# A change to a kernel

A Trainium2 kernel in raw Bass. Each change is traced through the code before it is run; then its result is given, and at the end why.

## The inputs

From the reference program:

~~~python
kernel_name = 'mk_decoder_postln_d4_seqx_r8_75f9c5'
~~~

The reference program's inputs, by name, type and shape:

~~~text
x: float32 [4, 256, 256]
ctx_1024: float32 [4, 256, 128]
mask_BxS2_bf1: bool [4, 256]
L0_attn_w_attn: float32 [768, 256]
L0_attn_b_attn: float32 [768]
L0_attn_w_proj: float32 [256, 256]
L0_attn_b_proj: float32 [256]
L0_xattn_in_proj_w: float32 [256, 128]
L0_xattn_conv_w: float32 [256, 4]
L0_xattn_conv_b: float32 [256]
L0_xattn_x_proj_w: float32 [40, 256]
L0_xattn_dt_proj_w: float32 [256, 8]
L0_xattn_dt_proj_b: float32 [256]
L0_xattn_A_log: float32 [256, 16]
L0_xattn_D: float32 [256]
L0_ffn_wg: float32 [256, 8]
L0_ffn_W: float32 [8, 256, 256]
L0_ffn_b: float32 [8, 256]
L1_attn_Wq: float32 [256, 2048]
L1_attn_bq: float32 [2048]
L1_attn_Wk: float32 [256, 128]
L1_attn_bk: float32 [128]
L1_attn_Wv: float32 [256, 128]
L1_attn_bv: float32 [128]
L1_attn_Wo: float32 [2048, 256]
L1_attn_bo: float32 [256]
L1_xattn_in_proj_w: float32 [256, 128]
L1_xattn_conv_w: float32 [256, 1, 4]
L1_xattn_conv_b: float32 [256]
L1_xattn_x_proj_w: float32 [40, 256]
L1_xattn_dt_proj_w: float32 [256, 8]
L1_xattn_dt_proj_b: float32 [256]
L1_xattn_A_log: float32 [256, 16]
L1_xattn_D: float32 [256]
L1_ffn_w_norm: float32 [256]
L1_ffn_w_gv: float32 [2048, 256]
L1_ffn_w_out: float32 [256, 1024]
L2_attn_Wqkv: float32 [256, 768]
L2_attn_Wproj: float32 [256, 256]
L2_attn_lambda_q1: float32 [8]
L2_attn_lambda_k1: float32 [8]
L2_attn_lambda_q2: float32 [8]
L2_attn_lambda_k2: float32 [8]
L2_xattn_Wq: float32 [256, 2048]
L2_xattn_Wk: float32 [128, 2048]
L2_xattn_Wv: float32 [128, 2048]
L2_xattn_Wo: float32 [2048, 256]
L2_xattn_gq: float32 [128]
L2_xattn_gk: float32 [128]
L2_ffn_Wq: float32 [256, 512]
L2_ffn_keys: float32 [4, 128, 2, 64]
L2_ffn_e_down: float32 [2048, 256]
L2_ffn_e_up: float32 [2048, 256]
L3_attn_Wq: float32 [256, 2048]
L3_attn_bq: float32 [2048]
L3_attn_Wk: float32 [256, 128]
L3_attn_bk: float32 [128]
L3_attn_Wv: float32 [256, 128]
L3_attn_bv: float32 [128]
L3_attn_Wo: float32 [2048, 256]
L3_attn_bo: float32 [256]
L3_xattn_Wq: float32 [256, 2048]
L3_xattn_Wk: float32 [128, 1024]
L3_xattn_Wv: float32 [128, 1024]
L3_xattn_Wo: float32 [2048, 256]
L3_ffn_in_gamma: float32 [256]
L3_ffn_in_beta: float32 [256]
L3_ffn_agg_w: float32 [256, 256]
L3_ffn_agg_b: float32 [256]
L3_ffn_pn_gamma: float32 [256]
L3_ffn_pn_beta: float32 [256]
L3_ffn_d1_w: float32 [256, 1024]
L3_ffn_d1_b: float32 [1024]
L3_ffn_d2_w: float32 [1024, 256]
L3_ffn_d2_b: float32 [256]
L3_ffn_bc_w: float32 [256, 256]
L3_ffn_bc_b: float32 [256]
L3_ffn_gate_w: float32 [256, 256]
L3_ffn_gate_b: float32 [256]
L3_ffn_out_gamma: float32 [256]
L3_ffn_out_beta: float32 [256]
~~~

## The kernel

This version passes the check below. Parts that the changes do not touch are left out, as marked.

~~~python
from contextlib import ExitStack, contextmanager
import numpy as np
import concourse.bass as bass
from concourse import mybir
F32 = mybir.dt.float32
BF16 = mybir.dt.bfloat16
U8 = mybir.dt.uint8
ALU = mybir.AluOpType
ACT = mybir.ActivationFunctionType
AX = mybir.AxisListType
P = 128
SEQS = 4
SEQ = 256
TOKENS = SEQS * SEQ
TILES = TOKENS // P
D = 256
CH = D // P
DC = 128
EPS = 1e-5
MASKED = -1e30
ROUND = 1.5 * 2.0 ** 23
# ... lines 22 to 28 stand in the diff
    def mark(self, ins):
        ins.then_inc(self.sem, 1)
        self.n += 1
    def join(self, eng):
        eng.wait_ge(self.sem, self.n if self.base is None else self.base + self.n)
    def link(self, eng, ins):
        self.mark(ins)
        self.join(eng)
    @contextmanager
    def loop(self, eng, count, per):
        start = self.n
        with eng.Fori(0, count) as i:
            self.base, self.n = i * per + start, 0
            yield i
            assert self.n == per, f"the body has {self.n} links, not {per}"
        self.base, self.n = None, start + count * per
class Arena:
    def __init__(self, tensor, words):
        self.tensor, self.words, self.at = tensor, words, 0
    def reset(self):
        self.at = 0
    def take(self, *shape, parts=P, dtype=F32):
        n = int(np.prod(shape))
        words = (n + 1) // 2 if dtype == BF16 else n
        words += words % 2
        assert self.at + words <= self.words, (self.at, words, self.words)
        ap = self.tensor[0:parts, self.at:self.at + words]
        self.at += words
        if dtype == BF16:
            ap = ap.bitcast(BF16)[:, 0:n]
        else:
            ap = ap[:, 0:n]
        if len(shape) == 2:
            return ap.rearrange("p (a b) -> p a b", a=shape[0])
        if len(shape) == 3:
            return ap.rearrange("p (a b c) -> p a b c", a=shape[0], b=shape[1])
        if len(shape) == 4:
            return ap.rearrange("p (a b c d) -> p a b c d", a=shape[0], b=shape[1], c=shape[2])
        return ap
def bcast(ap, axis, n):
    shape = list(ap.shape)
    return ap.unsqueeze(axis).broadcast_to(shape[:axis] + [n] + shape[axis:])
class Env:
    def __init__(self, nc, dram, ctx):
        self.nc, self.dram, self.ctx = nc, dram, ctx
        self.x_tok = self.sb("x_tok", [P, TILES, D])
        self.x_feat = self.sb("x_feat", [P, CH, TOKENS])
        self.ctx_feat = self.sb("ctx_feat", [P, TOKENS])
        self.ident = self.sb("ident", [P, P])
        self.ident_bf = self.sb("ident_bf", [P, P], BF16)
        self.causal_bf = self.sb("causal_bf", [P, 2 * P], BF16)
        self.ones = self.sb("ones", [P, P])
        self.ones_bf = self.sb("ones_bf", [1, P], BF16)
        self.neg_half = self.sb("neg_half", [P, 32])
        self.banks = ctx.enter_context(nc.psum_tensor("banks", [P, 8, BANK], F32))
        self.bank = [self.banks[:, i, :] for i in range(8)]
        self.arenas = [Arena(self.sb(f"arena{i}", [P, 9728]), 9728) for i in range(2)]
        self.big = Arena(self.sb("big", [P, 27648]), 27648)
# ... lines 87 to 94 left out
        self.consts_made = s("consts_made")
# ... lines 96 to 100 left out
        for k in range(SEM_SETS):
            self.sets.append([ctx.enter_context(nc.semaphore(f"set{k}_{n}")) for n in range(SET_SIZE)])
    def sb(self, name, shape, dtype=F32):
        return self.ctx.enter_context(self.nc.sbuf_tensor(name, shape, dtype))
    def sem(self, name):
        if self.set is None:
            return self.ctx.enter_context(self.nc.semaphore(name))
# ... lines 108 to 111 left out
    def renew_set(self, sp, l):
        if l >= SEM_SETS:
            sp.wait_ge(self.xt_ready, 4 * (l - 1))
            first = self.sets[l % SEM_SETS][0].num
            sp.sem_clear(range(first, first + SET_SIZE)).then_inc(self.renewed, 1)
    def wait_set(self, eng, l):
        if SEM_SETS <= l < len(LAYERS):
            eng.wait_ge(self.renewed, l - SEM_SETS + 1)
    def y_bank(self, tile):
        return self.bank[tile // 2][:, (tile % 2) * D:(tile % 2) * D + D]
    def wait_x_tok(self, eng, l):
        eng.wait_ge(*((self.x_ready, TILES * l) if l else (self.x_loaded, 48)))
    def wait_x_feat(self, eng, l):
        eng.wait_ge(*((self.xt_ready, 4 * l) if l else (self.x_loaded, 48)))
class LayerNorm:
    def __init__(self, e, l):
        self.e, self.l = e, l
    def vector(self, dve):
        e, nc, l = self.e, self.e.nc, self.l
        ch = e.dve_chain
        def normalise(pair):
            dve.wait_ge(e.rstd_ready, 4 * l + pair + 1)
            for t in (2 * pair, 2 * pair + 1):
                nc.vector.tensor_scalar(e.x_tok[:, t, :], e.x_tok[:, t, :], e.ln_mean_var[:, t, 0:1],
                                        e.ln_rstd[:, t:t + 1], ALU.subtract, ALU.mult).then_inc(e.x_ready, 1)
        for pair in range(TILES // 2):
            ts = slice(2 * pair, 2 * pair + 2)
# ... lines 139 to 146 left out
            nc.vector.tensor_scalar(e.ln_var_eps[:, ts], e.ln_mean_var[:, ts, 1], EPS, None, ALU.add).then_inc(e.var_ready, 1)
# ... lines 148 to 150 left out
    def gpsimd(self, pool):
        e, l = self.e, self.l
        if l == 0:
            pool.wait_ge(e.consts_made, 1)
        for pair in range(TILES // 2):
            ts = slice(2 * pair, 2 * pair + 2)
            pool.wait_ge(e.var_ready, 4 * l + pair + 1)
            e.nc.gpsimd.tensor_tensor(e.ln_rstd[:, ts], e.ln_var_eps[:, ts], e.neg_half[:, 0:2], ALU.pow).then_inc(e.rstd_ready, 1)
    def tensor(self, pe):
        e, nc, l = self.e, self.e.nc, self.l
        for pair in range(TILES // 2):
            pe.wait_ge(e.x_ready, TILES * l + 2 * pair + 2)
            for half in range(2):
                for c in range(CH):
                    last = nc.tensor.transpose(e.bank[4 + pair][:, c * D + half * P:c * D + half * P + P],
                                               e.x_tok[:, 2 * pair + half, c * P:(c + 1) * P], e.ident[:])
            last.then_inc(e.xt_psum, 1)
    def scalar(self, act):
        e, nc, l = self.e, self.e.nc, self.l
        for pair in range(TILES // 2):
            act.wait_ge(e.xt_psum, 4 * l + pair + 1)
            nc.scalar.activation(e.x_feat[:, :, pair * D:(pair + 1) * D],
                                 e.bank[4 + pair][:].rearrange("p (c t) -> p c t", c=CH), ACT.Copy).then_inc(e.xt_ready, 1)
# ... lines 174 to 209 stand in the diff
            self.lam_exp = a.take(2)
# ... lines 211 to 361 stand in the diff
                                               self.att_out[:, 2 * pair + half, c * P:(c + 1) * P], e.ident[:])
            last.then_inc(self.att_t_psum, 1)
        for t in range(TILES):
            if t % 2 == 0:
                pe.wait_ge(self.att_t_ready, t // 2 + 1)
            for c in range(CH):
                last = mm(e.y_bank(t), self.att_t[:, c, t * P:(t + 1) * P], self.proj_w[:, c, :], start=(c == 0), stop=(c == CH - 1))
# ... lines 369 to 447 stand in the diff
        e, nc, G = self.e, self.e.nc, self.groups
        B, a = e.bank, self.e.nc.scalar.activation
# ... lines 450 to 488 stand in the diff
BC = 2 * STATES
LOG1P = [float(v) for v in np.polynomial.chebyshev.Chebyshev.interpolate(
    lambda y: np.log1p(y) / y, 8, domain=[0, 1]).convert(kind=np.polynomial.Polynomial).coef]
class StateSpace:
    def __init__(self, e, l, arena, name):
        self.e, self.l, self.name = e, l, name
        a, big = arena, e.big
        a.reset(), big.reset()
        self.in_w = a.take(2 * P)
        self.small = a.take(CH, TAPS + 3)
        self.a_log = a.take(CH, STATES)
        self.a_neg = a.take(CH, STATES)
        self.xp_w = a.take(CH, 3 * BC + RANK)
        self.dt_w = a.take(D)
        self.dt_low = a.take(TOKENS)
        self.pick = a.take(BC, P, dtype=BF16)
        self.pick_rows = a.take(BC)
        self.zero_bf = a.take(BANK, dtype=BF16)
        self.parts = a.take(TOKENS, dtype=BF16)
        self.mid = a.take(TOKENS, dtype=BF16)
        self.low = a.take(TOKENS, dtype=BF16)
# ... lines 510 to 541 left out
    def sync(self, sp):
# ... lines 543 to 545 left out
        for dst, src in ((self.in_w, d[n + "_in_w"]), (self.small, d[n + "_small"]), (self.a_log, d[n + "_a_log"]),
                         (self.xp_w, d[n + "_xp_w"]), (self.dt_w[3 * BC:3 * BC + RANK, :], d[n + "_dt_w"]),
                         (self.pick_rows[0:3 * BC, :], d["pick_rows"])):
            sp.dma_start(dst, src).then_inc(self.s_loaded, 16)
    def tensor(self, pe):
        e, nc, B = self.e, self.e.nc, self.e.bank
# ... lines 552 to 557 left out
        for half in range(2):
            cols = slice(half * BANK, (half + 1) * BANK)
# ... lines 560 to 563 left out
        rows = slice(3 * BC, 3 * BC + RANK)
# ... lines 565 to 578 left out
        def add_up(k):
            for q in range(4):
                last = nc.tensor.matmul(B[4 + q][:], e.ident[:], self.out[k][:, q * BANK:(q + 1) * BANK], start=False, stop=False,
                                        skip_group_check=True)
            last.then_inc(self.s_out_summed, 1)
        pe.sem_inc(self.s_out_summed, 1)
# ... lines 585 to 604 left out
    def vector(self, dve):
        e, nc, B, ch = self.e, self.e.nc, self.e.bank, self.e.dve_chain
# ... lines 607 to 612 left out
        for j in range(CH):
            dve.wait_ge(self.s_padded, 2 * j + 2)
            acc = self.u[:, j, :].rearrange("p (b t) -> p b t", b=SEQS)
            for k in range(TAPS):
                src, tap = self.padded[:, j, :, k:k + SEQ], self.small[:, j, k:k + 1]
                ins = v.tensor_scalar(acc, src, tap, None, ALU.mult) if k == 0 else v.scalar_tensor_tensor(acc, src, tap, acc, ALU.mult, ALU.add)
                if k == TAPS - 1:
                    ins.then_inc(self.s_conved, 1)
                else:
                    ch.link(dve, ins)
        for half in range(2):
            cols = slice(half * BANK, (half + 1) * BANK)
            dve.wait_ge(self.s_dbl_psum, half + 1)
            rows = slice(3 * BC, 3 * BC + RANK)
            ins = v.tensor_copy(self.dt_low[rows, cols], B[half][rows, :])
            if half:
                ins.then_inc(self.s_dbl_read, 1)
        for half in range(2):
            cols, n = slice(half * BANK, (half + 1) * BANK), 3 * BC
# ... lines 632 to 636 left out
            ins = v.tensor_copy(self.parts[2 * BC:n, cols], self.low[2 * BC:n, cols])
            ins.then_inc(self.s_dbl_read, 1) if half else ch.mark(ins)
# ... lines 639 to 646 left out
        dve.sem_inc(self.s_b_read, 1)
        dve.sem_inc(self.s_scanned, 1)
        drive = self.drive.rearrange("p (j t) -> p j t", j=CH)
        with dve.Fori(0, STATES // 2) as i:
            for k in range(2):
# ... lines 652 to 654 left out
                for h in range(2):
                    cols = slice(h * BANK, (h + 1) * BANK)
# ... lines 657 to 663 left out
        for j in range(CH):
            for half in range(2):
                cols = slice(half * BANK, (half + 1) * BANK)
# ... lines 667 to 670 left out
        for j in range(CH):
            ins = v.tensor_tensor(self.du[:, j, :].rearrange("p (b t) -> p b t", b=SEQS), self.delta[:, j, :].rearrange("p (b t) -> p b t", b=SEQS),
                                  gate[:, j], ALU.mult)
            ch.mark(ins) if j == 0 else ins.then_inc(self.s_gated, 1)
    def scalar(self, act):
        e, nc, B, ch = self.e, self.e.nc, self.e.bank, self.e.act_chain
# ... lines 677 to 680 left out
        for j in range(CH):
            for half in range(2):
                act.wait_ge(self.s_in_psum, 2 * j + half + 1)
                a(self.padded[:, j, 2 * half:2 * half + 2, TAPS - 1:], B[4 + 2 * j + half][:].rearrange("p (b t) -> p b t", b=2), ACT.Copy).then_inc(self.s_padded, 1)
        ch.mark(a(self.gate, e.x_tok[:], ACT.Silu))
        for j in range(CH):
            act.wait_ge(self.s_conved, j + 1)
            a(self.u[:, j, :], self.u[:, j, :], ACT.Silu, bias=self.small[:, j, TAPS:TAPS + 1]).then_inc(self.s_u, 1)
        ch.link(act, nc.scalar.mul(self.a_neg, self.a_neg, -1.0))
        for j in range(CH):
            bias = self.small[:, j, TAPS + 1:TAPS + 2]
            for half in range(2):
                act.wait_ge(self.s_dt_psum, 2 * j + half + 1)
                cols = slice(half * BANK, (half + 1) * BANK)
                src = B[4 + 2 * j + half][:]
                ch.mark(a(self.du[:, j, cols], src, ACT.Relu, bias=bias))
                a(self.tiny[:, j, cols], src, ACT.Abs, bias=bias).then_inc(self.s_dt_act, 1)
        for j in range(CH):
            for half in range(2):
                act.wait_ge(self.s_dt_act, 2 * j + half + 1)
                cols = slice(half * BANK, (half + 1) * BANK)
                a(self.tiny[:, j, cols], self.tiny[:, j, cols], ACT.Exp, scale=-1.0).then_inc(self.s_delta, 1)
# ... lines 703 to 705 left out
        act.sem_inc(self.s_c_read, 1)
# ... lines 707 to 717 left out
    def gpsimd(self, pool):
# ... lines 719 to 724 left out
        with pool.Fori(0, STATES // 2) as i:
            for k in range(2):
# ... lines 727 to 729 left out
                self.e.nc.gpsimd.tensor_tensor(halves(self.out[k]), halves(self.state[k]), bcast(self.c_all[k], 1, CH), ALU.mult).then_inc(self.s_outed, 1)
DH = 128
class WideHeads:
    def __init__(self, e, l, arena, name, heads, kv, scale, mask=False, wo_heads=16, aside=None):
        self.e, self.l, self.name, self.heads, self.kv, self.scale, self.mask = e, l, name, heads, kv, scale, mask
        self.aside = aside
        self.unroll = {"shared": 2, "pair": 4, "each": 2}[kv] if heads > 1 else 1
        self.bias = kv == "shared"
        a, big = arena, e.big
# ... lines 739 to 743 left out
        self.probs, self.probs_t = a.take(2, 2, SEQ), a.take(2, 2, SEQ)
        self.neg_max, self.sums, self.inv = a.take(2, 2), a.take(2, 2), a.take(2, 2)
# ... lines 746 to 762 left out
        self.w_loaded = s(name + "_w_loaded")
# ... lines 764 to 766 left out
        self.proj_psum, self.proj_read, self.scored = s(name + "_proj_psum"), s(name + "_proj_read"), s(name + "_scored")
        self.maxed, self.exped, self.divided = s(name + "_maxed"), s(name + "_exped"), s(name + "_divided")
        self.turned, self.turn_read = s(name + "_turned"), s(name + "_turn_read")
        self.summed, self.out_read = s(name + "_summed"), s(name + "_out_read")
        self.prepared = s(name + "_prepared")
# ... lines 772 to 785 left out
    def place(self, i, r, take=None):
# ... lines 787 to 792 left out
    def parts(self, r, b, last):
# ... lines 794 to 802 left out
    def iterations(self, eng, body, chain=None, per=0):
# ... lines 804 to 808 left out
    def sync(self, sp):
# ... lines 810 to 812 left out
        loads = [(self.wo, d[n + "_wo"])]
# ... lines 814 to 820 left out
        for dst, src in loads:
            sp.dma_start(dst, src).then_inc(self.w_loaded, 16)
        def load_q(par, head):
            src = d[n + "_q_w"][bass.ds(head, 1)].rearrange("h p c f -> p (h c) f")
            sp.dma_start(self.q_w[:, par], src).then_inc(self.q_loaded[par], 16)
# ... lines 826 to 852 left out
        e, nc, B = self.e, self.e.nc, self.e.bank
        mm = nc.tensor.matmul
# ... lines 855 to 860 left out
        def produce(i, r, takes, first=None):
# ... lines 862 to 898 left out
        def score(i, u):
            b, r = u % 4, u // 4
            if b == 0:
                pe.wait_ge(self.proj_read, self.place(i, r) + 2 * (len(self.takes(r % self.unroll)) - (self.kv == "each")))
            ps, q, k = B[2 + u % 2], self.q[:, r % 2], self.k[:, self.kv_parity(r)]
            for h in range(2):
                last = mm(ps[:, h * SEQ:(h + 1) * SEQ], q[:, b * SEQ + h * P:b * SEQ + (h + 1) * P], k[:, b * SEQ:(b + 1) * SEQ],
                          start=True, stop=not self.mask)
                if self.mask:
                    last = mm(ps[:, h * SEQ:(h + 1) * SEQ], e.ones_bf[0:1, :], self.mask_row[0:1, b * SEQ:(b + 1) * SEQ], start=False, stop=True)
            last.then_inc(self.scored, 1)
# ... lines 910 to 947 left out
        e, nc, B, ch = self.e, self.e.nc, self.e.bank, self.e.dve_chain
# ... lines 949 to 968 left out
        def row_max(i, u):
            n = 4 * self.unroll * i + u
            dve.wait_ge(self.scored, n + 1)
            dst = self.raw_max[:, u % 2, :] if self.kv == "each" else self.neg_max[:, u % 2, :]
            ins = v.tensor_reduce(dst, B[2 + u % 2][:].rearrange("p (h k) -> p h k", h=2), AX.X, ALU.max, negate=True)
            if self.kv == "each":
                ch.link(dve, ins)
                b, r = u % 4, u // 4
                if b == 0:
                    dve.wait_ge(self.q_rooted, self.unroll * i + r + 1)
                ins = v.tensor_tensor(self.neg_max[:, u % 2, :], self.raw_max[:, u % 2, :], self.q_rs[:, r % 2, 2 * b:2 * b + 2], ALU.mult)
            ins.then_inc(self.maxed, 1)
# ... lines 981 to 1009 left out
        e, nc, B = self.e, self.e.nc, self.e.bank
# ... lines 1011 to 1013 left out
        def read(i, r, takes, first=None):
# ... lines 1015 to 1101 left out
        a, big = arena, e.big
        a.reset(), big.reset()
        self.wg = a.take(CH, EXPERTS)
        self.bias = a.take(D, parts=EXPERTS)
# ... lines 1106 to 1111 left out
        self.loaded, self.w_loaded, self.logit_psum = s(name + "_loaded"), s(name + "_w_loaded"), s(name + "_logit_psum")
        self.centred, self.exped, self.coef_ready = s(name + "_centred"), s(name + "_exped"), s(name + "_coef_ready")
# ... lines 1114 to 1119 left out
        for dst, src in ((self.wg, d[n + "_wg"]), (self.bias, d[n + "_b"]), (self.rank, d[n + "_rank"].partition_broadcast(P))):
# ... lines 1121 to 1123 left out
        e, nc, B, mm = self.e, self.e.nc, self.e.bank, self.e.nc.tensor.matmul
# ... lines 1125 to 1139 left out
        for half in range(2):
# ... lines 1141 to 1151 left out
        e, nc, B, ch, v = self.e, self.e.nc, self.e.bank, self.e.dve_chain, self.e.nc.vector
# ... lines 1153 to 1184 left out
        for half in range(2):
# ... lines 1186 to 1206 left out
        e, ch, v = self.e, self.e.dve_chain, self.e.nc.vector
# ... lines 1208 to 1219 left out
        a, big = arena, e.big
# ... lines 1221 to 1225 left out
        self.sq = a.take(TILES)
        self.ms, self.rs = a.take(TILES), a.take(TILES)
# ... lines 1228 to 1235 left out
        self.zero = big.take(BANK, dtype=BF16)
# ... lines 1237 to 1243 left out
        self.squared, self.rooted, self.x_q_ready = s(name + "_squared"), s(name + "_rooted"), s(name + "_x_q_ready")
# ... lines 1245 to 1247 left out
        self.out_psum, self.out_read = s(name + "_out_psum"), s(name + "_out_read")
# ... lines 1249 to 1252 left out
        for dst, src in ((self.gv_f, d[n + "_gv"]), (self.out_f, d[n + "_out"]), (self.w_norm, d[n + "_norm"].partition_broadcast(P))):
            sp.dma_start(dst, src).then_inc(self.loaded, 16)
    def tensor(self, pe):
        e, nc, B, mm = self.e, self.e.nc, self.e.bank, self.e.nc.tensor.matmul
# ... lines 1257 to 1263 left out
        for pair in range(4):
# ... lines 1265 to 1297 left out
        for pair in range(4):
# ... lines 1299 to 1304 left out
        e, nc, B, ch, v = self.e, self.e.nc, self.e.bank, self.e.dve_chain, self.e.nc.vector
# ... lines 1306 to 1327 left out
        ch.link(dve, v.tensor_reduce(self.amax, self.norm, AX.X, ALU.max, apply_absolute_value=True))
# ... lines 1329 to 1335 left out
        for pair in range(4):
# ... lines 1337 to 1361 left out
        e, nc, B, ch, a = self.e, self.e.nc, self.e.bank, self.e.act_chain, self.e.nc.scalar.activation
# ... lines 1363 to 1387 left out
        a, big = arena, e.big
# ... lines 1389 to 1418 left out
        for dst, src in ((self.q_w, d[n + "_q_w"]), (self.keys, d[n + "_keys"]), (self.up, d[n + "_up"])):
# ... lines 1420 to 1424 left out
        e, nc, B, mm = self.e, self.e.nc, self.e.bank, self.e.nc.tensor.matmul
# ... lines 1426 to 1477 left out
        e, nc, B, ch, v = self.e, self.e.nc, self.e.bank, self.e.dve_chain, self.e.nc.vector
# ... lines 1479 to 1512 left out
        e, B, a = self.e, self.e.bank, self.e.nc.scalar.activation
# ... lines 1514 to 1530 left out
        e, ch, tt = self.e, self.e.pool_chain, self.e.nc.gpsimd.tensor_tensor
        e.wait_x_feat(pool, self.l)
        last = self.weight[:, PK_EXPERTS - 1:PK_EXPERTS]
# ... lines 1534 to 1549 left out
THOUGHT_STEPS = 4
# ... lines 1551 to 1555 left out
        a, big = arena, e.big
# ... lines 1557 to 1560 left out
        self.rows = a.take(4, D, parts=1)
        self.small_gains = a.take(4, D, parts=SEQS)
        self.pick = a.take(SEQS, P, parts=SEQS)
        self.zero = a.take(BANK, dtype=BF16)
        self.thought, self.normed, self.spread_in = (a.take(D, parts=SEQS) for _ in range(3))
# ... lines 1566 to 1573 left out
        self.loaded, self.prepared, self.gate_psum, self.gate_ready = s(name + "_loaded"), s(name + "_prepared"), s(name + "_gate_psum"), s(name + "_gate_ready")
# ... lines 1575 to 1583 left out
        for dst, src in ((self.gate_w, d[n + "_gate_w"]), (self.rows, d[n + "_rows"]), (self.small_gains, d[n + "_small_gains"].unsqueeze(0).broadcast_to([SEQS, 4, D])),
                         (self.agg_w, d[n + "_agg_w"]), (self.bc_w, d[n + "_bc_w"]), (self.gains, d[n + "_gains"].partition_broadcast(P)),
                         (self.d1_b, d[n + "_d1_b"]), (self.pick, d["pick_seq"])):
# ... lines 1587 to 1589 left out
        for dst, src in ((self.d1_w, d[n + "_d1_w"]), (self.d2_w, d[n + "_d2_w"])):
# ... lines 1591 to 1878 left out
~~~

## The check

Each version is built for the chip and then run in the instruction-level simulator with its race detector on. The run must end, and the outputs must be finite and agree with the reference within bounds. A version can fail by a data race, a semaphore race, a deadlock, NaN or inf, wrong values, a read of memory that it has not written, or a refusal by the build. The simulator fills memory that was never written with NaN and refuses most reads of bytes that still belong to an earlier tile.

## Change 1, to the kernel above

~~~diff
--- before.py
+++ after.py
@@ -22,7 +22,7 @@
 BANK = 512
 LAYERS = range(12)
 LANES, LANES_AT = 16, 2
-SEM_SETS, SET_SIZE = 4, 26
+SEM_SETS, SET_SIZE = 4, 32
 class Chain:
     def __init__(self, sem):
         self.sem, self.n, self.base = sem, 0, None
@@ -174,36 +174,37 @@
     def sync(self, sp):
         pass
 class SmallHeads:
-    SLOTS = 3
     def __init__(self, e, l, arena, name, groups, width, scale, diff):
         self.e, self.l, self.name = e, l, name
         self.groups, self.width, self.scale, self.diff = groups, width, scale, diff
+        self.per_block, self.units = 32 // width, 4 * groups
         a, big = arena, e.big
         a.reset(), big.reset()
         self.qk_w = a.take(groups, 2, CH, P)
         self.v_w = a.take(CH, D)
         self.proj_w = a.take(CH, D)
-        self.qk_b = a.take(groups, 2)
-        self.row_one = a.take(1)
-        self.inv = a.take(4, 8)
-        self.probs_t = a.take(self.SLOTS, 2, 4 * P)
+        self.probs_t = a.take(2, 4, 4 * P)
+        self.compact_w = self.probs_t.rearrange("p u j t -> p (u j t)")[:, 0:8 * P].rearrange("p (k s c f) -> p k s c f", k=2, s=2, c=CH)
+        self.inv = a.take(2, 32)
         if not diff:
+            self.qk_b = a.take(2, 2)
             self.v_b = a.take(D)
             self.proj_b = a.take(D)
         self.q = big.take(groups, TOKENS)
         self.k = big.take(groups, TOKENS)
         q_words = self.q.rearrange("p g t -> p (g t)")
+        k_words = self.k.rearrange("p g t -> p (g t)")
         self.v = big.take(TILES, 16, 32)
-        self.att = big.take(TILES, 64 * groups)
-        self.max_cols = big.take(2, TILES, P)
-        self.out_t = big.take(2, SEQ)
-        spare = iter(range(0, 4))
-        part = lambda: q_words[:, (n := next(spare)) * CH * TOKENS:(n + 1) * CH * TOKENS]
-        self.att_t = part().rearrange("p (c t) -> p c t", c=CH)
+        self.stage = big.take(2, 2, TOKENS)
+        self.out_first = big.take(TOKENS)
+        self.max_cols = big.take(2, 4, TILES)
+        self.max_rows = big.take(groups, P, parts=32)
+        self.att = k_words[:, 0:TILES * 64 * groups].rearrange("p (t d) -> p t d", t=TILES)
+        self.att_t = q_words[:, (groups - 2) * TOKENS:groups * TOKENS].rearrange("p (c t) -> p c t", c=CH)
         self.att_out = self.att
         if diff:
-            self.att_out = part().rearrange("p (t d) -> p t d", t=TILES)
-            self.sq = part().rearrange("p (n d) -> p n d", d=16)
+            self.att_out = k_words[:, 4096:6144].rearrange("p (t d) -> p t d", t=TILES)
+            self.sq = k_words[:, 6144:8192].rearrange("p (n d) -> p n d", d=16)
             self.lam_in = a.take(4, width)
             self.lam_prod = a.take(2, width)
             self.lam_dot = a.take(2)
@@ -211,151 +212,148 @@
             self.lam = a.take(1)
             self.ms = a.take(TILES * 16)
             self.rms = a.take(TILES * 16)
-        self.n_loads = 16 * (4 if diff else 6)
+        self.n_loads = 16 * (4 if diff else 5 + 4 * groups)
         s = e.sem
         self.w_loaded, self.prepared = s(name + "_w_loaded"), s(name + "_prepared")
+        self.k_cleared = s(name + "_k_cleared")
         self.cleared, self.x_biased = s(name + "_cleared"), s(name + "_x_biased")
         self.v_psum, self.v_ready = s(name + "_v_psum"), s(name + "_v_ready")
-        self.proj_psum, self.proj_read = s(name + "_proj_psum"), s(name + "_proj_read")
+        self.proj_psum, self.staged = s(name + "_proj_psum"), s(name + "_staged")
+        self.moved = [s(f"{name}_moved{b}") for b in range(2)]
         self.scored, self.maxed = s(name + "_scored"), s(name + "_maxed")
-        self.max_psum, self.max_read = s(name + "_max_psum"), s(name + "_max_read")
+        self.max_psum, self.max_read, self.rows_moved = s(name + "_max_psum"), s(name + "_max_read"), s(name + "_rows_moved")
         self.scored_t, self.exped, self.masked = s(name + "_scored_t"), s(name + "_exped"), s(name + "_masked")
         self.summed, self.sum_read = s(name + "_summed"), s(name + "_sum_read")
-        self.out_psum, self.out_read = s(name + "_out_psum"), s(name + "_out_read")
+        self.turned, self.normed = s(name + "_turned"), s(name + "_normed")
         self.att_t_psum, self.att_t_ready = s(name + "_att_t_psum"), s(name + "_att_t_ready")
         if diff:
             self.lam_dots, self.lam_exps = s(name + "_lam_dots"), s(name + "_lam_exps")
+            self.diffed, self.squared = s(name + "_diffed"), s(name + "_squared")
             self.msq, self.rooted, self.att_ready = s(name + "_msq"), s(name + "_rooted"), s(name + "_att_ready")
     def sync(self, sp):
-        e, l, d, n = self.e, self.l, self.e.dram, self.name
+        e, l, d, n, w = self.e, self.l, self.e.dram, self.name, self.width
         if l >= 2:
             sp.wait_ge(e.xt_ready, 4 * (l - 1))
-        loads = [(self.v_w, d[n + "_v_w"]), (self.qk_w, d[n + "_qk_w"].rearrange("g p s c f -> p g s c f")), (self.proj_w, d[n + "_proj_w"])]
+        loads = [(self.qk_w, d[n + "_qk_w"].rearrange("g p s c f -> p g s c f")), (self.v_w, d[n + "_v_w"]), (self.proj_w, d[n + "_proj_w"])]
         if not self.diff:
-            loads += [(self.qk_b, d[n + "_qk_b"]), (self.v_b, d[n + "_v_b"].rearrange("a b -> (a b)").partition_broadcast(P)),
+            loads += [(self.v_b, d[n + "_v_b"].rearrange("a b -> (a b)").partition_broadcast(P)),
                       (self.proj_b, d[n + "_proj_b"].rearrange("a b -> (a b)").partition_broadcast(P))]
+            for g in range(self.groups):
+                blk, at = divmod(g, self.per_block)
+                for j in range(4):
+                    row = (4 * at + j) * w
+                    loads += [(self.qk_b[row:row + w, blk, :], d[n + "_qk_b"][32 * j:32 * j + w, g, :])]
         else:
             loads += [(self.lam_in, d[n + "_lam"].partition_broadcast(P))]
         for dst, src in loads:
             sp.dma_start(dst, src).then_inc(self.w_loaded, 16)
+        e.wait_x_feat(sp, l)
+        sp.wait_ge(e.consts_made, 1)
+        sp.wait_ge(self.k_cleared, 1)
+        for j in range(4):
+            row = 32 * j + w
+            sp.dma_start(self.k[row:row + 1].rearrange("o g t -> o (g t)"), e.ones[0:TILES * self.groups, :]).then_inc(self.moved[0], 16)
+        for blk in range(2):
+            for s in range(2):
+                sp.wait_ge(self.staged, 4 * blk + 2 * s + 2)
+                sp.wait_ge(self.cleared, 1)
+                for at in range(self.per_block):
+                    for j in range(4):
+                        row = (4 * at + j) * w
+                        dst = (self.k if s else self.q)[32 * j:32 * j + w, blk * self.per_block + at, :]
+                        sp.dma_start(dst, self.stage[row:row + w, s, blk, :]).then_inc(self.moved[blk], 16)
+        for g in range(self.groups):
+            sp.wait_ge(self.max_read, g + 1)
+            for j in range(4):
+                row = 32 * j + w
+                sp.dma_start(self.q[row:row + 1, g, :], self.max_rows[8 * j:8 * j + 8, g, :]).then_inc(self.rows_moved, 16)
     def rows(self, j):
-        return slice(32 * j, 32 * j + self.width + 1)
-    def turn_bank(self, m):
-        return 4 + m % 4
-    def pieces(self):
-        out = []
-        for it in range(self.groups + 2):
-            for b in range(4):
-                if it < self.groups:
-                    out.append(("proj", it, b))
-                if b == 0 and it >= 2:
-                    out.append(("max", it - 2, 1))
-                if b == 3 and 1 <= it <= self.groups:
-                    out.append(("max", it - 1, 0))
-        return out
-    def read_before(self, eng, order, m):
-        if m >= 4:
-            kind, g, n = order[m - 4]
-            if kind == "proj":
-                eng.wait_ge(self.proj_read, 4 * g + n + 1)
-            else:
-                eng.wait_ge(self.max_read, 2 * g + n + 1)
+        return slice(32 * j, 32 * j + 32)
+    def out_t(self, g):
+        return self.out_first if g == 0 else self.q[:, g - 1, :]
     def tensor(self, pe):
         e, nc, l = self.e, self.e.nc, self.l
         B, G, mm = e.bank, self.groups, self.e.nc.tensor.matmul
         e.wait_x_feat(pe, l)
-        pe.wait_ge(self.w_loaded, self.n_loads)
+        pe.wait_ge(self.prepared, 1)
+        for blk in range(2):
+            for s in range(2):
+                for half in range(2):
+                    bank = B[4 * (1 - blk) + 2 * s + half]
+                    for c in range(CH):
+                        last = mm(bank, self.compact_w[:, blk, s, c, :], e.x_feat[:, c, half * BANK:(half + 1) * BANK], start=(c == 0), stop=(c == CH - 1))
+                    last.then_inc(self.proj_psum, 1)
+        pe.wait_ge(self.staged, 4)
         for t in range(TILES):
             for c in range(CH):
-                last = mm(e.y_bank(t), e.x_feat[:, c, t * P:(t + 1) * P], self.v_w[:, c, :], start=(c == 0), stop=(c == CH - 1))
+                last = mm(B[4 + t // 2][:, (t % 2) * D:(t % 2 + 1) * D], e.x_feat[:, c, t * P:(t + 1) * P], self.v_w[:, c, :], start=(c == 0), stop=(c == CH - 1))
             if t % 2:
                 last.then_inc(self.v_psum, 1)
-        order = self.pieces()
-        def mask(bank, lhs_t, rhs):
-            blocks = bank[:, 0:3 * P].rearrange("p (a b) -> p a b", b=P)
-            return mm(blocks[:, 0:3:2, :], lhs_t, bcast(rhs, 1, 2), start=True, stop=False, skip_group_check=True)
-        causal = e.causal_bf[:, P:2 * P]
-        def project(m, g, n):
-            s, half = divmod(n, 2)
-            self.read_before(pe, order, m)
-            for c in range(CH):
-                last = mm(B[self.turn_bank(m)][:], self.qk_w[:, g, s, c, :], e.x_feat[:, c, half * BANK:(half + 1) * BANK], start=(c == 0), stop=(c == CH - 1))
-            last.then_inc(self.proj_psum, 1)
-        def turn_max(m, g, half):
-            self.read_before(pe, order, m)
-            pe.wait_ge(self.maxed, 4 * g + 2 * half + 2)
-            for t in range(4):
-                last = nc.tensor.transpose(B[self.turn_bank(m)][:, t * P:(t + 1) * P], self.max_cols[:, g % 2, 4 * half + t, :], e.ident[:])
-            last.then_inc(self.max_psum, 1)
-        def score(g, b):
-            u = 4 * g + b
-            if u == 0:
-                pe.wait_ge(self.v_ready, 4)
+        def score(u):
+            g, b = divmod(u, 4)
+            slot = 4 * (u % 2)
+            if u < 2:
+                pe.wait_ge(*((self.v_ready, 4) if u else (self.staged, 8)))
             else:
-                pe.wait_ge(self.maxed, u)
-            pe.wait_ge(self.proj_read, 4 * g + 3 + b // 2)
+                pe.wait_ge(self.maxed, u - 1)
+            if b == 0 and g % self.per_block == 0:
+                pe.wait_ge(self.moved[g // self.per_block], 16 * (8 * self.per_block + 4 * (g == 0)))
+            if b == 1 and g:
+                pe.wait_ge(self.max_read, g)
             for j in range(4):
-                mask(B[j], e.ident_bf[:], causal)
+                blocks = B[slot + j][:, 0:3 * P].rearrange("p (a b) -> p a b", b=P)
+                mm(blocks[:, 0:3:2, :], e.ident_bf[:], bcast(e.causal_bf[:, P:2 * P], 1, 2), start=True, stop=False, skip_group_check=True)
             for h in range(2):
                 for j in range(4):
-                    last = mm(B[j][:, h * P:(2 * h + 1) * P], self.q[self.rows(j), g, b * SEQ + h * P:b * SEQ + (h + 1) * P],
+                    last = mm(B[slot + j][:, h * P:(2 * h + 1) * P], self.q[self.rows(j), g, b * SEQ + h * P:b * SEQ + (h + 1) * P],
                               self.k[self.rows(j), g, b * SEQ:b * SEQ + (h + 1) * P], start=False, stop=True, skip_group_check=True)
             last.then_inc(self.scored, 1)
-        for m, (kind, g, n) in enumerate(order):
-            if kind == "proj":
-                project(m, g, n)
-                if g:
-                    score(g - 1, n)
-            else:
-                if g == G - 1 and n == 0:
-                    for b in range(4):
-                        score(g, b)
-                turn_max(m, g, n)
-        def score_t(i):
-            u, p = divmod(i, 2)
+        def turn_max(g):
+            pe.wait_ge(self.maxed, 4 * g + 4)
+            nc.tensor.transpose(B[4][0:32, 3 * P:4 * P], self.max_cols[:, g % 2].rearrange("p j t -> p (j t)"), e.ident[:]).then_inc(self.max_psum, 1)
+        for u in range(self.units):
+            score(u)
+            if u % 4 == 0 and u:
+                turn_max(u // 4 - 1)
+        turn_max(G - 1)
+        def score_t(u):
             g, b = divmod(u, 4)
-            slot = 2 * (i % self.SLOTS)
-            if i == 0:
-                pe.wait_ge(self.maxed, 4 * G)
-                pe.wait_ge(self.proj_read, 4 * G)
-                pe.wait_ge(self.max_read, 2 * G)
-            if i >= self.SLOTS:
-                pe.wait_ge(self.exped, i - self.SLOTS + 1)
+            slot = 4 * (u % 2)
+            if u == 0:
+                pe.wait_ge(self.rows_moved, 16 * 4 * G)
+            if u >= 2:
+                pe.wait_ge(self.exped, 2 * (u - 2) + 2)
+                pe.wait_ge(self.sum_read, u - 1)
             for kc in range(2):
-                for r in range(2):
-                    rows = self.rows(2 * p + r)
-                    last = mm(B[slot + r][:, kc * SEQ:kc * SEQ + (2 - kc) * P], self.k[rows, g, b * SEQ + kc * P:b * SEQ + (kc + 1) * P],
+                for j in range(4):
+                    rows = self.rows(j)
+                    last = mm(B[slot + j][:, kc * SEQ:kc * SEQ + (2 - kc) * P], self.k[rows, g, b * SEQ + kc * P:b * SEQ + (kc + 1) * P],
                               self.q[rows, g, b * SEQ + kc * P:(b + 1) * SEQ], start=True, stop=True, skip_group_check=True)
             last.then_inc(self.scored_t, 1)
         def sum_up(u):
             g, b = divmod(u, 4)
+            slot = 4 * (u % 2)
             pe.wait_ge(self.masked, 2 * u + 2)
-            if u >= 2:
-                pe.wait_ge(self.out_read, u - 1)
-            for kc in range(2):
+            for half, kc, first in ((0, 0, True), (1, 0, True), (1, 1, False)):
                 for j in range(4):
-                    probs = self.probs_t[:, (2 * u + j // 2) % self.SLOTS, j % 2, kc * SEQ:kc * SEQ + (2 - kc) * P]
-                    last = mm(B[6 + u % 2][32 * j:32 * j + 32, kc * P:SEQ], self.v[:, 2 * b + kc, 4 * (g % 4) + j, :], probs,
-                              start=(kc == 0), stop=(kc == 1), skip_group_check=True)
+                    at = kc * SEQ + (half - kc) * P
+                    last = mm(B[slot + half][32 * j:32 * j + 32, 3 * P:4 * P], self.v[:, 2 * b + kc, 4 * (g % 4) + j, :],
+                              self.probs_t[:, u % 2, j, at:at + P], start=first, stop=(half == kc), skip_group_check=True)
             last.then_inc(self.summed, 1)
-        def turn_out(u):
-            pe.wait_ge(self.sum_read, u + 1)
-            for t in range(2):
-                last = nc.tensor.transpose(B[6 + u % 2][:, SEQ + t * P:SEQ + (t + 1) * P], self.out_t[:, u % 2, t * P:(t + 1) * P], e.ident[:])
-            last.then_inc(self.out_psum, 1)
         score_t(0)
-        score_t(1)
-        for u in range(4 * G):
-            if u + 1 < 4 * G:
-                score_t(2 * u + 2)
+        for u in range(self.units):
+            if u + 1 < self.units:
+                score_t(u + 1)
             sum_up(u)
-            if u + 1 < 4 * G:
-                score_t(2 * u + 3)
-            if u:
-                turn_out(u - 1)
-        turn_out(4 * G - 1)
-        pe.wait_ge(*((self.att_ready, 1) if self.diff else (self.out_read, 4 * G)))
+        pe.wait_ge(self.sum_read, self.units)
+        for g in range(G):
+            if g >= 4:
+                pe.wait_ge(self.normed, g - 3)
+            for t in range(TILES):
+                last = nc.tensor.transpose(B[2 * (g % 4) + t // 4][:, (t % 4) * P:(t % 4 + 1) * P], self.out_t(g)[:, t * P:(t + 1) * P], e.ident[:])
+            last.then_inc(self.turned, 1)
         for pair in range(4):
+            pe.wait_ge(*((self.att_ready, pair + 1) if self.diff else (self.normed, G)))
             for half in range(2):
                 for c in range(CH):
                     last = nc.tensor.transpose(B[4 + pair][:, c * D + half * P:c * D + half * P + P],
@@ -369,79 +367,75 @@
             if t % 2:
                 last.then_inc(e.y_ready, 1)
     def vector(self, dve):
-        e, nc, w, G = self.e, self.e.nc, self.width, self.groups
+        e, nc, G = self.e, self.e.nc, self.groups
         B, ch = e.bank, e.dve_chain
         dve.wait_ge(self.w_loaded, self.n_loads)
         if self.diff:
             ch.link(dve, nc.vector.tensor_tensor(self.lam_prod, self.lam_in[:, 0:4:2, :], self.lam_in[:, 1:4:2, :], ALU.mult))
             nc.vector.tensor_reduce(self.lam_dot, self.lam_prod, AX.X, ALU.add).then_inc(self.lam_dots, 1)
-            ch.link(dve, nc.vector.memset(self.qk_b, 0.0))
         else:
             ch.mark(nc.vector.tensor_scalar(self.qk_b[:, :, 0], self.qk_b[:, :, 0], self.scale, None, ALU.mult))
-        ch.link(dve, nc.vector.tensor_reduce(self.row_one, e.ident[:, w:P:32], AX.X, ALU.add))
-        nc.vector.tensor_scalar(self.qk_b[:, :, 1], self.qk_b[:, :, 1], self.row_one, None, ALU.add).then_inc(self.prepared, 1)
+        for blk in range(2):
+            for s in range(2):
+                for c in range(CH):
+                    heads = self.qk_w[:, blk * self.per_block:(blk + 1) * self.per_block, s, c, :].rearrange("p g (j f) -> p g j f", f=32)
+                    ch.mark(nc.vector.tensor_copy(self.compact_w[:, blk, s, c, :].rearrange("p (g j f) -> p g j f", g=self.per_block, j=4), heads[:, :, :, 0:self.width]))
+        ch.join(dve)
+        dve.sem_inc(self.prepared, 1)
         e.wait_x_feat(dve, self.l)
-        ch.link(dve, nc.vector.memset(self.max_cols, 0.0))
-        dve.wait_ge(self.cleared, 1)
+        nc.vector.memset(self.k, 0.0).then_inc(self.k_cleared, 1)
+        dve.wait_ge(self.cleared, 2)
         for pair in range(4):
             dve.wait_ge(self.v_psum, pair + 1)
             heads = lambda ap: ap.rearrange("p (h d) -> p h d", d=16)
             for half in range(2):
-                src, dst = heads(B[pair][:, half * D:(half + 1) * D]), self.v[:, 2 * pair + half, :, 0:16]
+                src, dst = heads(B[4 + pair][:, half * D:(half + 1) * D]), self.v[:, 2 * pair + half, :, 0:16]
                 ins = nc.vector.tensor_copy(dst, src) if self.diff else nc.vector.tensor_tensor(dst, src, heads(self.v_b), ALU.add)
                 ins.then_inc(self.v_ready, 1) if half else ch.mark(ins)
-        def row_max(g, b):
-            dve.wait_ge(self.scored, 4 * g + b + 1)
+        for u in range(self.units):
+            g, b = divmod(u, 4)
+            slot = 4 * (u % 2)
+            dve.wait_ge(self.scored, u + 1)
+            if b == 0 and g >= 2:
+                dve.wait_ge(self.max_psum, g - 1)
             for h in range(2):
-                ins = nc.vector.tensor_reduce(self.max_cols[:, g % 2, 2 * b + h, w:P:32], e.banks[:, 0:4, h * P:3 * h * P + (1 - h) * P],
+                ins = nc.vector.tensor_reduce(self.max_cols[:, g % 2, :, 2 * b + h], e.banks[:, slot:slot + 4, h * P:3 * h * P + (1 - h) * P],
                                               AX.X, ALU.max, negate=True)
                 ins.then_inc(self.maxed, 1) if h else ch.mark(ins)
-        def take_max(m, g, half):
-            dve.wait_ge(self.max_psum, 2 * g + half + 1)
-            cols = self.q[:, g, half * BANK:(half + 1) * BANK]
-            nc.vector.tensor_tensor(cols, cols, B[self.turn_bank(m)][:], ALU.add).then_inc(self.max_read, 1)
-        for m, (kind, g, n) in enumerate(self.pieces()):
-            if kind == "proj":
-                if g:
-                    row_max(g - 1, n)
-            else:
-                if g == G - 1 and n == 0:
-                    for b in range(4):
-                        row_max(g, b)
-                take_max(m, g, n)
-        def take_sums(u):
+        for u in range(self.units):
+            g, b = divmod(u, 4)
+            slot = 4 * (u % 2)
             dve.wait_ge(self.summed, u + 1)
-            if u >= 2:
-                dve.wait_ge(self.out_psum, u - 1)
-            nc.vector.tensor_copy(self.out_t[:, u % 2, :], B[6 + u % 2][:, 0:SEQ]).then_inc(self.sum_read, 1)
-        def normalise(u):
-            g, b = divmod(u, 4)
-            dve.wait_ge(self.out_psum, u + 1)
-            tok = B[6 + u % 2][:, SEQ:2 * SEQ].rearrange("p (n d) -> p n d", d=32)
-            ch.link(dve, nc.vector.reciprocal(self.inv[:, b, :], tok[:, :, 16]))
-            for t in range(2):
-                ins = nc.vector.tensor_tensor(self.att[:, 2 * b + t, g * 64:(g + 1) * 64].rearrange("p (j d) -> p j d", d=16),
-                                              tok[:, 4 * t:4 * t + 4, 0:16], bcast(self.inv[:, b, 4 * t:4 * t + 4], 2, 16), ALU.mult)
-                ins.then_inc(self.out_read, 1) if t else ch.mark(ins)
-        for u in range(4 * G):
-            take_sums(u)
-            if u:
-                normalise(u - 1)
-        normalise(4 * G - 1)
+            nc.vector.tensor_copy(self.out_t(g)[:, b * SEQ:(b + 1) * SEQ].rearrange("p (h t) -> p h t", h=2),
+                                  e.banks[:, slot:slot + 2, 3 * P:4 * P]).then_inc(self.sum_read, 1)
+        for g in range(G):
+            dve.wait_ge(self.turned, g + 1)
+            tok = e.banks[:, 2 * (g % 4):2 * (g % 4) + 2, :].rearrange("p k (t d) -> p (k t) d", d=32)
+            inv = self.inv[:, g % 2, :]
+            ch.link(dve, nc.vector.reciprocal(inv, tok[:, :, 16]))
+            nc.vector.tensor_tensor(self.att[:, :, g * 64:(g + 1) * 64].rearrange("p t (j d) -> p t j d", d=16),
+                                    tok[:, :, 0:16].rearrange("p (t j) d -> p t j d", j=4),
+                                    bcast(inv.rearrange("p (t j) -> p t j", j=4), 3, 16), ALU.mult).then_inc(self.normed, 1)
         if self.diff:
             dve.wait_ge(self.lam_exps, 1)
             ch.link(dve, nc.vector.tensor_tensor(self.lam, self.lam_exp[:, 1:2], self.lam_exp[:, 0:1], ALU.subtract))
             ch.link(dve, nc.vector.tensor_scalar(self.lam, self.lam, -self.diff, None, ALU.add))
-            dve.wait_ge(self.out_read, 4 * G)
+            dve.wait_ge(self.normed, G)
             d = self.att_out
-            ch.link(dve, nc.vector.scalar_tensor_tensor(d, self.att[:, :, D:2 * D], self.lam, self.att[:, :, 0:D], ALU.mult, ALU.add))
-            heads = d.rearrange("p t (h d) -> p (t h) d", d=16)
-            ch.link(dve, nc.vector.tensor_tensor(self.sq, heads, heads, ALU.mult))
-            ch.link(dve, nc.vector.tensor_reduce(self.ms, self.sq, AX.X, ALU.add))
-            nc.vector.tensor_scalar(self.ms, self.ms, 1 / 16, EPS, ALU.mult, ALU.add).then_inc(self.msq, 1)
-            dve.wait_ge(self.rooted, 1)
-            ch.link(dve, nc.vector.reciprocal(self.ms, self.rms))
-            nc.vector.scalar_tensor_tensor(heads, heads, 1.0 - self.diff, bcast(self.ms, 2, 16), ALU.mult, ALU.mult).then_inc(self.att_ready, 1)
+            for pair in range(4):
+                ts = slice(2 * pair, 2 * pair + 2)
+                nc.vector.scalar_tensor_tensor(d[:, ts, :], self.att[:, ts, D:2 * D], self.lam, self.att[:, ts, 0:D], ALU.mult, ALU.add).then_inc(self.diffed, 1)
+            for pair in range(4):
+                heads = slice(32 * pair, 32 * pair + 32)
+                dve.wait_ge(self.squared, pair + 1)
+                ch.link(dve, nc.vector.tensor_reduce(self.ms[:, heads], self.sq[:, heads, :], AX.X, ALU.add))
+                nc.vector.tensor_scalar(self.ms[:, heads], self.ms[:, heads], 1 / 16, EPS, ALU.mult, ALU.add).then_inc(self.msq, 1)
+            for pair in range(4):
+                heads = slice(32 * pair, 32 * pair + 32)
+                dve.wait_ge(self.rooted, pair + 1)
+                ch.link(dve, nc.vector.reciprocal(self.ms[:, heads], self.rms[:, heads]))
+                out = d[:, 2 * pair:2 * pair + 2, :].rearrange("p t (h d) -> p (t h) d", d=16)
+                nc.vector.scalar_tensor_tensor(out, out, 1.0 - self.diff, bcast(self.ms[:, heads], 2, 16), ALU.mult, ALU.mult).then_inc(self.att_ready, 1)
         else:
             dve.wait_ge(self.x_biased, 1)
     def scalar(self, act):
@@ -450,39 +444,53 @@
         if self.diff:
             act.wait_ge(self.lam_dots, 1)
             a(self.lam_exp, self.lam_dot, ACT.Exp).then_inc(self.lam_exps, 1)
-        act.wait_ge(self.prepared, 1)
+        else:
+            act.wait_ge(self.prepared, 1)
         e.wait_x_feat(act, self.l)
-        for m, (kind, g, n) in enumerate(self.pieces()):
-            if kind == "proj":
-                s, half = divmod(n, 2)
-                act.wait_ge(self.proj_psum, 4 * g + n + 1)
-                a((self.k if s else self.q)[:, g, half * BANK:(half + 1) * BANK], B[self.turn_bank(m)][:], ACT.Identity,
-                  bias=self.qk_b[:, g, s:s + 1], scale=1.0 if s else self.scale).then_inc(self.proj_read, 1)
-        for i in range(8 * G):
-            slot = i % self.SLOTS
-            act.wait_ge(self.scored_t, i + 1)
-            if i >= self.SLOTS:
-                act.wait_ge(self.summed, (i - self.SLOTS) // 2 + 1)
-            a(self.probs_t[:, slot, :, 0:3 * P], e.banks[:, 2 * slot:2 * slot + 2, 0:3 * P], ACT.Exp).then_inc(self.exped, 1)
+        for blk in range(2):
+            for s in range(2):
+                for half in range(2):
+                    act.wait_ge(self.proj_psum, 4 * blk + 2 * s + half + 1)
+                    dst, src = self.stage[:, s, blk, half * BANK:(half + 1) * BANK], B[4 * (1 - blk) + 2 * s + half][:]
+                    scale = 1.0 if s else self.scale
+                    ins = a(dst, src, ACT.Copy, scale=scale) if self.diff else a(dst, src, ACT.Identity, bias=self.qk_b[:, blk, s:s + 1], scale=scale)
+                    ins.then_inc(self.staged, 1)
+        for g in range(G):
+            act.wait_ge(self.max_psum, g + 1)
+            a(self.max_rows[:, g, :], B[4][0:32, 3 * P:4 * P], ACT.Copy).then_inc(self.max_read, 1)
+        for u in range(self.units):
+            act.wait_ge(self.scored_t, u + 1)
+            if u >= 2:
+                act.wait_ge(self.summed, u - 1)
+            for n in range(2):
+                bank = 4 * (u % 2) + 2 * n
+                a(self.probs_t[:, u % 2, 2 * n:2 * n + 2, 0:3 * P], e.banks[:, bank:bank + 2, 0:3 * P], ACT.Exp).then_inc(self.exped, 1)
         if self.diff:
-            act.wait_ge(self.msq, 1)
-            a(self.rms, self.ms, ACT.Sqrt).then_inc(self.rooted, 1)
+            for pair in range(4):
+                act.wait_ge(self.diffed, pair + 1)
+                a(self.sq[:, 32 * pair:32 * pair + 32, :].rearrange("p h d -> p (h d)"),
+                  self.att_out[:, 2 * pair:2 * pair + 2, :].rearrange("p t d -> p (t d)"), ACT.Square).then_inc(self.squared, 1)
+            for pair in range(4):
+                act.wait_ge(self.msq, pair + 1)
+                a(self.rms[:, 32 * pair:32 * pair + 32], self.ms[:, 32 * pair:32 * pair + 32], ACT.Sqrt).then_inc(self.rooted, 1)
         for pair in range(4):
             act.wait_ge(self.att_t_psum, pair + 1)
             a(self.att_t[:, :, pair * D:(pair + 1) * D], B[4 + pair][:].rearrange("p (c t) -> p c t", c=CH), ACT.Copy).then_inc(self.att_t_ready, 1)
     def gpsimd(self, pool):
         e, nc = self.e, self.e.nc
         e.wait_x_feat(pool, self.l)
+        nc.gpsimd.memset(self.q, 0.0).then_inc(self.cleared, 1)
         nc.gpsimd.memset(self.v, 1.0).then_inc(self.cleared, 1)
-        zero = pool.to_reg(0.0)
-        for i in range(8 * self.groups):
-            pool.wait_ge(self.exped, i + 1)
-            blocks = self.probs_t[:, i % self.SLOTS].rearrange("p r (a b) -> p (r a) b", b=SEQ)[:, :, 0:P]
-            nc.gpsimd.affine_select(blocks, blocks, [[0, 4], [1, P]], ALU.is_ge, zero, base=0, channel_multiplier=-1).then_inc(self.masked, 1)
         if not self.diff:
             pool.wait_ge(self.w_loaded, self.n_loads)
             e.wait_x_tok(pool, self.l)
             nc.gpsimd.tensor_tensor(e.x_tok[:], e.x_tok[:], bcast(self.proj_b, 1, TILES), ALU.add).then_inc(self.x_biased, 1)
+        zero = pool.to_reg(0.0)
+        for u in range(self.units):
+            for n in range(2):
+                pool.wait_ge(self.exped, 2 * u + n + 1)
+                blocks = self.probs_t[:, u % 2, 2 * n:2 * n + 2, :].rearrange("p r (a b) -> p (r a) b", b=SEQ)[:, :, 0:P]
+                nc.gpsimd.affine_select(blocks, blocks, [[0, 4], [1, P]], ALU.is_ge, zero, base=0, channel_multiplier=-1).then_inc(self.masked, 1)
 STATES = 16
 RANK = 8
 TAPS = 4
~~~

### Trace

1. The hunks, in diff order.
 - `SET_SIZE` 26→32.
 - `SmallHeads.__init__`: new `compact_w` (alias of `probs_t`), `stage`, `out_first`, `max_rows`. `att`, `att_out` and `sq` move into k's words, `att_t` into q's tail.
 - New semaphores `k_cleared`, `staged`, `moved[2]`, `rows_moved`, `turned`, `normed`, `diffed`, `squared`.
 - `sync`: mid-layer DMAs for the ones rows, head blocks and max rows.
 - `tensor`: compact projections, v in banks 4–7, scores in two slots of four banks, sums in columns 384:512, group-wise turning at the end.
 - `vector`, `scalar`, `gpsimd`: matching loops; the x_tok bias moves earlier.

2. Does the semaphore set fit? The common names: w_loaded, prepared, k_cleared, cleared, x_biased, v_psum, v_ready, proj_psum, staged, moved×2, scored, maxed, max_psum, max_read, rows_moved, scored_t, exped, masked, summed, sum_read, turned, normed, att_t_psum, att_t_ready, which is 25. The diff form adds 7: 32, exactly `SET_SIZE`. Four sets are 128 of the 256 on the core, of which some are reserved; the few others are partly left out.

3. Space. The v layout of 16 slots gives groups 4 with width 16, and diff groups 8 with width 8. Diff arena words: 4096+512+512+4096+64+32+16+2+2+2+128+128 = 9590, under 9728, a margin of 552 bytes per partition. Diff big: 8192+8192+4096+4096+1024+64+1024 = 26688, under 27648. Both fit their arenas, whose size does not change.

4. Load counts: diff 3+1 = 4; plain 3+2+4·groups, matching `5 + 4 * groups`. The qk_b rows `(4*at+j)*w` cover 0..127 for w=16, so no bias row is unwritten.

5. `compact_w` takes 2·2·2·128 = 1024 words, which is `8*P`. DVE writes it after `w_loaded`, joins, then `sem_inc(self.prepared)`, and PE waits `prepared`. Does ACT's Exp overwrite it early? `probs_t` is first written after `scored_t` 1, behind every projection in PE order, and MATMULs complete in program order. The v_w load reaches PE through `prepared` as well.

6. Projection banks `4*(1-blk)+2*s+half`: block 0 uses 4–7, block 1 uses 0–3. V goes into 4–7 after `staged` 4. score(0) uses 0–3 after `staged` 8, and score(1) uses 4–7 after `v_ready` 4. score(2) waits `maxed` 1, the reading of unit 0. Last unit u=31: waits `maxed` 30, the reading of unit 29, same slot.

7. Zeroing and DMAs. Pool clears q (`cleared` 1), then v (`cleared` 2); DVE clears k (`k_cleared`). SP waits `k_cleared` before the ones rows and `cleared` 1 before the copies, and DVE waits `cleared` 2 before writing v. Can `moved` be met by part of the transfers? moved[0] gets 4 + 2·4·per_block DMAs: 36·16 = 576 for diff, and the wait asks 16·(32+4). moved[1] gets 32·16 = 512, and the wait asks that. Only full totals are waited for, so partial completions cannot fill in for one another.

8. The ones DMA has destination [1, 8192] and source [64, 128]; each max row has [1, 1024] against [8, 128]. Element counts and order agree: row 8j+t, column p is token 128t+p. Whether the builder accepts unequal shapes is not stated by the Trainium skill. No printed line forbids it, so this remains a risk. All starts and steps are legal, with partitions in dim 0.

9. Max turn. DVE fills `max_cols[:, g % 2, :, 2b+h]` for all j. PE transposes [128, 32] to `B[4][0:32, 384:512]`. Is bank 4 free? turn_max(0) follows score(4), which is in banks 0–3, and waits `maxed` 4, so unit 3 in banks 4–7 has been read. score(5) waits `max_read` 1 before reusing bank 4. The last turn waits `maxed` 4G. max_cols reuse at g=2 waits `max_psum` 1. At u=8, turn_max(0) has only needed `maxed` 4, so no cycle arises.

10. Could the -max row reach a first-pass score? SP writes q row w of group g after `max_read` g+1, behind every score of g. In the first pass that row is 0 against ones in k. Rows w+1..31 are zero in both, so 32-row contractions do not alter the values. score_t(0) waits `rows_moved` 64·G, the full count, which also implies that bank 4 was read before score_t(1).

11. Second pass. score_t(2) waits `exped` 2 and `sum_read` 1. sum_up(0) waits `masked` 2, so ACT has left both bank pairs before PE writes columns 384:512 there. Do the starts destroy partial sums? Order (0,0), (1,0), (1,1): each start clears only its bank and its own 32-partition quadrant, and half 1's kc=1 follows its own start with none between. Probability offsets 0, 128, 256 match query chunks 0, 1, 1 against keys 0, 0, 1. The select covers 0:128 and 256:384 of each j. Exp(u=2) waits `summed` 1. The pairs hold at u=31 too: sum_up waits `masked` 64.

12. `out_t(g)` overwrites q[:, g-1] while group g is summed. PE has by then issued score_t(u+1) of group g or later, and `summed` comes after all of g-1. The first write for g=1 waits `summed` 5. The last one, q[:, G-2], shares words with att_t, but ACT writes att_t only after `att_t_psum`, behind all turns.

13. Turning: g uses banks 2(g%4), +1; g=4 waits `normed` 1 and g=7 waits `normed` 4. tok index k·16+(t%4)·4+j = 4t+j, which fits `inv` of 32. The product has three free dims. inv slot 0 is rewritten at g=2 behind the product of g=0, and the wait of the linked reciprocal of g=1 lies between.

14. Diff tail. diffed→Square→squared→reduce (linked)→msq→Sqrt→rooted→reciprocal (linked)→att_ready, four pairs of 32 heads and 512 elements. The in-place product follows `squared`, so ACT has finished reading. Regions 0:4096, 4096:6144 and 6144:8192 are disjoint. PE waits `att_ready` pair+1.

15. Does SP blocking mid-layer starve anyone? Layer l's weights are queued first, and layer l+1's loads come from the later sync and are needed only after. SP's waits are met by DVE, ACT and Pool without further SP work except the copies it has itself queued. The places where constants and x are loaded are left out; `consts_made` ≥ 1 is the same wait that Pool uses. The earlier x_tok addition waits x_feat, x_tok and `w_loaded`, and DVE still waits `x_biased`.

16. Forecast: no printed line yields a race or a cycle. The riskiest new access is the bank-4 max transpose beside the scores, closed by `if b == 1 and g: pe.wait_ge(self.max_read, g)`. The residual risk is the unequal DMA shapes and unseen setup lines. A pass is expected.

Verdict before the run: it passes the check (chance of passing: 77 in 100).

### Result

The version passed the check. It also gave the right result on a Trainium2 chip.

## Why change 1 passed

A near version failed with a data race:

~~~text
RaceCondition: Single-core race (core 0)
READ(big) without proper synchronization with prior op WRITE(big) that updates set2_15 to 16, but this READ only waited on set2_15 >= 0. The prior op is SDMA packets on HWDGE queue of SP (qSPDynamicHW) engines 0,1,2,3,4,5,6,7,8,9,10,11,12,13,14,15 (#109 on engine 0).
Prior Instruction I-191 :  SP DMACopy wait:S[set2_2]>=1 out=[dt.float32@big_set+229376:[[27648, 1], [128, 64], [1, 128]]] in=[dt.float32@ones_set:[[128, 64], [1, 1], [1, 128]]] queue=qSPDynamicHW mode=Copy oob_is_err=True cce_op=AluOpType.bypass single_packet=False ant_dge_precooked=False  update:S[set2_15]+=16
[cut]
~~~

From that version to this one:

~~~diff
--- before.py
+++ after.py
@@ -21,5 +21,5 @@
 ROUND = 1.5 * 2.0 ** 23
 BANK = 512
-LAYERS = range(7)
+LAYERS = range(12)
 LANES, LANES_AT = 16, 2
 SEM_SETS, SET_SIZE = 4, 32
@@ -253,5 +253,5 @@
         for j in range(4):
             row = 32 * j + w
-            sp.dma_start(self.k[row:row + 1].rearrange("o g t -> o (g t)"), e.ones[0:TILES * self.groups, :]).then_inc(self.rows_moved, 16)
+            sp.dma_start(self.k[row:row + 1].rearrange("o g t -> o (g t)"), e.ones[0:TILES * self.groups, :]).then_inc(self.moved[0], 16)
         for blk in range(2):
             for s in range(2):
@@ -298,5 +298,5 @@
                 pe.wait_ge(self.maxed, u - 1)
             if b == 0 and g % self.per_block == 0:
-                pe.wait_ge(self.moved[g // self.per_block], 16 * 8 * self.per_block)
+                pe.wait_ge(self.moved[g // self.per_block], 16 * (8 * self.per_block + 4 * (g == 0)))
             if b == 1 and g:
                 pe.wait_ge(self.max_read, g)
@@ -321,5 +321,5 @@
             slot = 4 * (u % 2)
             if u == 0:
-                pe.wait_ge(self.rows_moved, 16 * 4 * (G + 1))
+                pe.wait_ge(self.rows_moved, 16 * 4 * G)
             if u >= 2:
                 pe.wait_ge(self.exped, 2 * (u - 2) + 2)
~~~

The easiest place to break is the ones row of `k`. Four DMAs write it, and the first-pass `score` already reads it, because `rows(j)` returns `slice(32 * j, 32 * j + 32)`, which includes row `32 * j + w`.

Here those DMAs increment `self.moved[0]`, and `score(0)` waits for `16 * (8 * self.per_block + 4 * (g == 0))`. With eight groups that is 16·36 = 576, the whole total. Later scores follow this wait on the PE queue.

The near version sent the same DMAs to `rows_moved` and let `score(0)` wait for only 16·32 = 512 on `moved[0]`. Its first wait on `rows_moved` stood in `score_t(0)`, after every first-pass score.

The message fits. Counted in creation order, set2_2 is `k_cleared` and set2_15 is `rows_moved`. Offset 229376 = 8·27648 + 8192 is row 8 of `k`, so I-191 is the copy for j = 0 at width 8. The reader is not named; likely it is a first-pass score matmul.

The deciding rule comes from the DMA page of the Trainium skill and from the message: the full increment of a DMA's own semaphore shows that its data landed; the count on another semaphore need not.

The trace in hindsight. The forecast was right. Step 7 decided it: 36·16 = 576 increments on `moved[0]`, and a wait for all of them. Step 10 adds that the first pass multiplies the ones in `k` by a zero row of `q`, but does not say that this read is why the ones must be waited for. 

The result settles step 8's doubt about unequal DMA shapes; the message also shows such a copy built as 64 runs of 128. It settles as well the left-out setup lines behind steps 2 and 15.

By the code, the near version's early read meets a `q` row that is zero, so its values would likely be unharmed on a chip (not run).

To carry over. When a DMA fills one row of an operand, find the first matmul whose partition slice includes that row, even where the other factor is zero. Check that this matmul waits for the full count on the semaphore which that DMA increments, itself or through another engine that has waited for it.
